# Two-layer graph network: normalized adjacency convolution, then masked eight-head attention

A Trainium2 kernel in raw Bass, and a series of changes to it. Each change is traced through the code, then its result is given.

layer0_and_diagonal normalizes T tiles of x on VectorE and ScalarE, transposes and multiplies them by w0 on TensorE as high and low float16 parts, and then multiplies each transposed adjacency tile by the stored support. A second normalization follows, and GpSimd adds x1 to give the rows that are stored as the output. VectorE also counts adjacency entries equal to one, and attention_layer runs only if the count is positive; without any such entry the softmax puts all weight on the diagonal, which the first pass has already written. attention_layer projects keys and queries, scores each tile for eight heads in PSUM, averages the softmaxes into factor, transposes it into score and multiplies by h2. Semaphores order every engine, with two slots for most buffers in the first layer and single wide buffers carved from x1 in the second.

## The inputs

The reference program's inputs, by name, type and shape:

~~~text
x: float32 [3327, 512]
adj: float32 [3327, 3327]
L0_gnn_weight: float32 [512, 512]
L0_gnn_bias: float32 [512]
L1_gnn_rel_pair_index: int32 [10000, 2]
L1_gnn_Wq: float32 [512, 512]
L1_gnn_bq: float32 [512]
L1_gnn_Wk: float32 [512, 512]
L1_gnn_bk: float32 [512]
~~~

## The kernel

This version passes the check below.

~~~python
from contextlib import ExitStack
import concourse.bass as bass
from concourse import mybir
P = 128
Q = 32
QUADS = P // Q
BANK = 512
ALU = mybir.AluOpType
ACT = mybir.ActivationFunctionType
AX = mybir.AxisListType
F32 = mybir.dt.float32
F16 = mybir.dt.float16
BF16 = mybir.dt.bfloat16
I32 = mybir.dt.int32
U32 = mybir.dt.uint32
HEADS = 8
EPS = 1e-5
MASKED = 1e30
SELF_SCORE = 1e-7
W_SCALE = 64.0
H_SCALE = 8.0
ADJ_SCALE = 256.0
SUP_SCALE = 64.0
class Tile:
    def __init__(self, half, odd):
        self.half, self.odd = half, odd
        self.n = half * 2 + odd
        self.fixed = isinstance(half, int)
    def __add__(self, k):
        return Tile(self.half + (self.odd + k) // 2, (self.odd + k) % 2)
    def within(self, a, b):
        return not self.fixed or a <= self.n < b
def fixed(n):
    return Tile(n // 2, n % 2)
def over_tiles(eng, step, first, loop, tail, end):
    for n in range(first, loop):
        step(fixed(n))
    if tail > loop:
        with eng.Fori(loop // 2, tail // 2) as i:
            step(Tile(i, 0))
            step(Tile(i, 1))
    for n in range(tail, end):
        step(fixed(n))
def wait(eng, sem, count):
    if not isinstance(count, int) or count > 0:
        eng.wait_ge(sem, count)
def row_parts(rows):
    full = rows - rows % 16
    return [(a, b) for a, b in ((0, full), (full, rows)) if b > a]
def quad_parts(last, short):
    return [(q, a, b) for q in range(QUADS) for a, b in (row_parts(short) if last and q == QUADS - 1 else [(0, Q)])]
def dram_rows(tensor, first, rows, quads, stride, col, cols):
    width = tensor.shape[1]
    return bass.AP(tensor.tensor, first * width + col, [[width, rows], [stride * width, quads], [1, cols]])
def gnn_kernel(nc, x, adj, w0, b0, pairs, wq, bq, wk, bk, out):
    N, D = x.shape
    T = -(-N // P)
    NP = T * P
    assert D == BANK and T % 2 == 0 and T >= 16 and 0 < NP - N < Q
    with ExitStack() as ctx:
        def sb(name, shape, dt):
            return ctx.enter_context(nc.sbuf_tensor(name, shape, dt))
        mem = {
            "x1": sb("x1", [P, T, D], F32),
            "sup": sb("sup", [P, T * D], F32),
            "work": sb("work", [P, 4 * NP], F32),
            "ident": sb("ident", [P, P], F32),
            "ones": sb("ones", [P, 1], F32),
            "rstd": sb("rstd", [P, T], F32),
            "nmr": sb("nmr", [P, T], F32),
            "adjT": sb("adjT", [P, NP], F32),
            "weights": sb("weights", [P, 4 * D], F32),
            "rows_out": sb("rows_out", [P, 2, D], F32),
            "h": sb("h", [P, 2, D], F32),
            "hT": sb("hT", [P, 4 * D], F16),
            "bias": sb("bias", [P, D], F32),
            "flag": sb("flag", [1, 1], I32),
        }
        psum = ctx.enter_context(nc.psum_tensor("psum", [P, 8, BANK], F32))
        layer0_and_diagonal(nc, mem, psum, x, adj, w0, b0, out)
        ones_found = nc.values_load(mem["flag"][0:1, 0:1], min_val=0, max_val=P * NP)
        with nc.If(ones_found > 0):
            attention_layer(nc, mem, psum, adj, pairs, wq, bq, wk, bk, out)
def layer0_and_diagonal(nc, mem, psum, x, adj, w0, b0, out):
    N, D = x.shape
    C = D // P
    T = -(-N // P)
    NP = T * P
    QUARTER = NP // QUADS
    SHORT = Q - (NP - N)
    HALVES = 2
    CHUNKS = 4
    CUTS = [k * T // CHUNKS for k in range(CHUNKS + 1)]
    S_STEPS = (-6, 2, T - 8, T + 1)
    M_STEPS = (-1, 2, T - 4, T)
    with ExitStack() as ctx:
        def sb(name, shape, dt):
            return ctx.enter_context(nc.sbuf_tensor(name, shape, dt))
        def sem(name):
            return ctx.enter_context(nc.semaphore(name))
        x1, ident, ones, bias = mem["x1"], mem["ident"], mem["ones"], mem["bias"]
        rstd, nmr, rows_out, h, flag = mem["rstd"], mem["nmr"], mem["rows_out"], mem["h"], mem["flag"]
        sup = [mem["sup"][:, k * T * D // 2:(k + 1) * T * D // 2].bitcast(F16)
               .rearrange("p (t d) -> p t d", d=D) for k in range(2)]
        sup_hi, sup_lo = sup
        work = mem["work"]
        adj_raw = [work[:, k * NP:(k + 1) * NP] for k in range(2)]
        at = [work[:, (2 + k) * NP:(3 + k) * NP].bitcast(F16) for k in range(2)]
        at_hi = [a[:, 0:NP] for a in at]
        at_lo = [a[:, NP:2 * NP] for a in at]
        adjT = mem["adjT"]
        w_raw = work[:, 3 * NP:3 * NP + C * D].rearrange("p (c d) -> p c d", c=C)
        w_halves = mem["weights"][:].bitcast(F16)
        w_hi = w_halves[:, 0:C * D].rearrange("p (c d) -> p c d", c=C)
        w_lo = w_halves[:, C * D:2 * C * D].rearrange("p (c d) -> p c d", c=C)
        hT_hi = mem["hT"][:, 0:2 * D].rearrange("p (k d) -> p k d", k=2)
        hT_lo = mem["hT"][:, 2 * D:4 * D].rearrange("p (k d) -> p k d", k=2)
        bn6 = sb("bn6", [P, 2, 6], F32)
        mv = sb("mv", [P, 2, 2], F32)
        ve = sb("ve", [P, 2], F32)
        sd = sb("sd", [P, 2], F32)
        r0 = sb("r0", [P, 2], F32)
        r1 = sb("r1", [P, 2], F32)
        ones_seen = sb("ones_seen", [P, T * HALVES], F32)
        held = sb("held", [P, 1], F32)
        ones_of_row = sb("ones_of_row", [P, 1], F32)
        ps_hT, ps_sup, ps_acc = ([psum[:, b + k, :] for k in range(2)] for b in (0, 2, 4))
        ps_flag = psum[0:1, 6, 0:1]
        is_one = psum[:, 0:4, :].rearrange("p b n -> p (b n)")[:, 0:NP // HALVES]
        x_in = [sem(f"x_in{q}") for q in range(QUADS)]
        adj_in = [sem(f"adj_in{k}") for k in range(2)]
        stored = [sem(f"stored{k}") for k in range(2)]
        w_in = sem("w_in")
        bias_in = sem("bias_in")
        padded = sem("padded")
        blank = sem("blank")
        ident_done = sem("ident_done")
        ones_done = sem("ones_done")
        w_hi_done = sem("w_hi_done")
        w_lo_done = sem("w_lo_done")
        linked = sem("linked")
        var_done = sem("var_done")
        root_done = sem("root_done")
        stat_done = sem("stat_done")
        h_done = sem("h_done")
        hT_done = sem("hT_done")
        hhi_done = sem("hhi_done")
        hlo_done = sem("hlo_done")
        sup_done = sem("sup_done")
        shi_done = sem("shi_done")
        slo_done = sem("slo_done")
        bias_added = sem("bias_added")
        adjT_done = sem("adjT_done")
        ahi_done = sem("ahi_done")
        alo_done = sem("alo_done")
        counted = sem("counted")
        acc_done = sem("acc_done")
        x1_done = sem("x1_done")
        h2_done = sem("h2_done")
        rows_done = sem("rows_done")
        row_ones = sem("row_ones")
        all_ones = sem("all_ones")
        flag_done = sem("flag_done")
        block = ctx.enter_context(nc.Block())
        def last(t):
            return t.fixed and t.n == T - 1
        def adj_parts(t):
            if not last(t):
                return [(q, 0, QUADS, 0, Q) for q in range(QUADS)]
            return [(q, first, n, a, b) for q in range(QUADS)
                    for first, n, a, b in [(0, QUADS - 1, 0, Q)] + [(QUADS - 1, 1, a, b) for a, b in row_parts(SHORT)]]
        def made(t):
            return t.n + CHUNKS
        def adj_landed(t):
            before = t.half * 16 * QUADS
            return before + 16 * len(adj_parts(t))
        @block.sync
        def _(sp):
            def load_x(t):
                for q in range(QUADS):
                    wait(sp, x_in[q], t.half * 16)
                    here = x[bass.ds(q * QUARTER + t.n * Q, 2 * Q), :] if not (last(t + 1) and q == QUADS - 1) else None
                    if here is not None:
                        sp.dma_start(x1[q * Q:(q + 1) * Q, bass.ds(t.n, 2), :],
                                     here.rearrange("(t i) d -> i t d", i=Q)).then_inc(x_in[q], 16)
                        continue
                    sp.wait_ge(padded, 1)
                    for tile, a, b in [(t.n, 0, Q)] + [(t.n + 1, a, b) for a, b in row_parts(SHORT)]:
                        first = q * QUARTER + tile * Q
                        sp.dma_start(x1[q * Q + a:q * Q + b, tile, :],
                                     x[first + a:first + b, :]).then_inc(x_in[q], 16)
            load_x(fixed(0))
            sp.dma_start(bias[:], b0.rearrange("(a d) -> a d", a=1).broadcast_to([P, D])).then_inc(bias_in, 16)
            with sp.Fori(1, T // 2 - 1) as i:
                load_x(Tile(i, 0))
            load_x(fixed(T - 2))
            def load_adj(t):
                for q, first, n, a, b in adj_parts(t):
                    cols = QUARTER if q < QUADS - 1 else N - q * QUARTER
                    dst = adj_raw[t.odd].rearrange("p (r c) -> p r c", r=QUADS)[q * Q + a:q * Q + b,
                                                                                 first:first + n, 0:cols]
                    sp.dma_start(dst, dram_rows(adj, first * QUARTER + t.n * Q + a, b - a, n, QUARTER,
                                                q * QUARTER, cols)).then_inc(adj_in[t.odd], 16)
            def store(t):
                sp.wait_ge(rows_done, t.n + 1)
                for q, a, b in quad_parts(last(t), SHORT):
                    sp.dma_start(out[bass.ds(q * QUARTER + t.n * Q + a, b - a), :],
                                 rows_out[q * Q + a:q * Q + b, t.odd, :]).then_inc(stored[t.odd], 16)
            sp.wait_ge(padded, 1)
            load_adj(fixed(0))
            load_adj(fixed(1))
            def step(m):
                if m.within(-1, T - 3):
                    sp.wait_ge(counted, (m.n + 2) * HALVES)
                    load_adj(m + 3)
                if m.within(1, T):
                    store(m + -1)
            over_tiles(sp, step, *M_STEPS)
            store(fixed(T - 1))
            sp.wait_ge(stored[0], 16 * QUADS * (T // 2))
            sp.wait_ge(stored[1], 16 * (QUADS * (T // 2 - 1) + len(quad_parts(True, SHORT))))
        @block.gpsimd
        def _(pool):
            nc.gpsimd.memset(ident[:], 0.0).then_inc(blank, 1)
            pool.wait_ge(blank, 1)
            nc.gpsimd.affine_select(out=ident[:], in_=ident[:], compare_op=ALU.not_equal, fill=1.0, base=0,
                                    pattern=[[-1, P]], channel_multiplier=1).then_inc(ident_done, 1)
            pool.wait_ge(bias_in, 16)
            def add_bias(t):
                pool.wait_ge(h_done, t.n + 1)
                nc.gpsimd.tensor_tensor(x1[:, t.n, :], x1[:, t.n, :], bias[:], ALU.add).then_inc(bias_added, 1)
            def add_rows(t):
                pool.wait_ge(h2_done, t.n + 1)
                nc.gpsimd.tensor_tensor(rows_out[:, t.odd, :], rows_out[:, t.odd, :], x1[:, t.n, :],
                                        ALU.add).then_inc(rows_done, 1)
            over_tiles(pool, add_bias, 0, 0, T, T)
            over_tiles(pool, add_rows, 0, 0, T, T)
        @block.scalar
        def _(act):
            act.dma_start(w_raw, w0.rearrange("(c p) n -> p c n", p=P)).then_inc(w_in, 16)
            def root(n, count):
                act.wait_ge(var_done, count)
                nc.scalar.activation(sd[:, 0:n], ve[:, 0:n], ACT.Sqrt).then_inc(root_done, 1)
            def normalize(t):
                act.wait_ge(stat_done, t.half + 1)
                wait(act, hT_done, t.n - 1)
                nc.scalar.activation(h[:, t.odd, :], x1[:, t.n, :], ACT.Relu, bias=nmr[:, bass.ds(t.n, 1)],
                                     scale=rstd[:, bass.ds(t.n, 1)]).then_inc(h_done, 1)
            def h_high(t):
                act.wait_ge(hT_done, t.n + 1)
                wait(act, sup_done, t.n - 1)
                nc.scalar.activation(hT_hi[:, t.odd, :], ps_hT[t.odd], ACT.Copy,
                                     scale=H_SCALE).then_inc(hhi_done, 1)
            def sup_high(t):
                act.wait_ge(sup_done, t.n + 1)
                nc.scalar.activation(sup_hi[:, t.n, :], ps_sup[t.odd], ACT.Copy,
                                     scale=SUP_SCALE / (W_SCALE * H_SCALE)).then_inc(shi_done, 1)
            def adj_high(t):
                act.wait_ge(adjT_done, made(t))
                wait(act, acc_done, t.n - 1)
                nc.scalar.activation(at_hi[t.odd], adjT[:], ACT.Copy, scale=ADJ_SCALE).then_inc(ahi_done, 1)
            def adj_high_chunk(k):
                cols = slice(CUTS[k] * P, CUTS[k + 1] * P)
                act.wait_ge(adjT_done, k + 1)
                nc.scalar.activation(at_hi[0][:, cols], adjT[:, cols], ACT.Copy, scale=ADJ_SCALE).then_inc(ahi_done, 1)
            def step(s):
                if s.within(-1, T - 1):
                    h_high(s + 1)
                if s.odd == 0 and s.within(-4, T - 4):
                    root(2, s.half + 3)
                if s.within(1, T + 1):
                    sup_high(s + -1)
                if s.within(-3, T - 3):
                    normalize(s + 3)
                if s.fixed and s.n == -1:
                    act.wait_ge(w_in, 16)
                    for c in range(C):
                        nc.scalar.activation(w_hi[:, c, :], w_raw[:, c, :], ACT.Copy,
                                             scale=W_SCALE).then_inc(w_hi_done, 1)
                if s.fixed and T - 4 <= s.n < T:
                    adj_high_chunk(s.n - (T - 4))
            over_tiles(act, step, *S_STEPS)
            def normalize_x1(t):
                act.wait_ge(stat_done, T // 2 + t.n + 1)
                wait(act, stored[t.odd], t.half * 16 * QUADS)
                nc.scalar.activation(rows_out[:, t.odd, :], x1[:, t.n, :], ACT.Relu,
                                     bias=nmr[:, bass.ds(t.n, 1)],
                                     scale=rstd[:, bass.ds(t.n, 1)]).then_inc(h2_done, 1)
            def step2(m):
                if m.within(0, T - 1):
                    adj_high(m + 1)
                if m.within(1, T):
                    root(1, (m + -1).n + T // 2 + 1)
                    normalize_x1(m + -1)
            over_tiles(act, step2, *M_STEPS)
            root(1, T + T // 2)
            normalize_x1(fixed(T - 1))
        @block.vector
        def _(dve):
            def link(ins, count):
                ins.then_inc(linked, 1)
                dve.wait_ge(linked, count)
            def hold():
                nc.vector.memset(held[:], 0.0)
            def spread(t, k):
                if k == 0:
                    hold()
                return nc.vector.bn_stats(bn6[:, k, :], x1[:, t.n, :])
            def variances(ins, n, base):
                link(ins, base + 1)
                hold()
                for k in range(n):
                    ins = nc.vector.bn_aggr(mv[:, k, :], bn6[:, k, :])
                link(ins, base + 2)
                nc.vector.tensor_scalar(ve[:, 0:n], mv[:, 0:n, 1], EPS, None, ALU.add).then_inc(var_done, 1)
            def scales(first, n, base, count):
                dve.wait_ge(root_done, count)
                link(nc.vector.reciprocal(r0[:, 0:n], sd[:, 0:n]), base + 3)
                link(nc.vector.tensor_tensor(r1[:, 0:n], r0[:, 0:n], r0[:, 0:n], ALU.mult), base + 4)
                link(nc.vector.tensor_tensor(r1[:, 0:n], r1[:, 0:n], ve[:, 0:n], ALU.mult), base + 5)
                link(nc.vector.tensor_scalar(r1[:, 0:n], r1[:, 0:n], -0.5, 1.5, ALU.mult, ALU.add), base + 6)
                link(nc.vector.tensor_tensor(rstd[:, bass.ds(first.n, n)], r0[:, 0:n], r1[:, 0:n], ALU.mult),
                     base + 7)
                nc.vector.scalar_tensor_tensor(out=nmr[:, bass.ds(first.n, n)], in0=mv[:, 0:n, 0], scalar=-1.0,
                                               in1=rstd[:, bass.ds(first.n, n)], op0=ALU.mult,
                                               op1=ALU.mult).then_inc(stat_done, 1)
            LINKS = 7
            nc.vector.memset(x1[P - Q:P, T - 1, :], 0.0)
            for k in range(2):
                padding = adj_raw[k].rearrange("p (r c) -> p r c", r=QUADS)[P - Q:P, :, QUARTER - (NP - N):QUARTER]
                ins = nc.vector.memset(padding, 0.0)
            ins.then_inc(padded, 1)
            nc.vector.memset(ones[:], 1.0).then_inc(ones_done, 1)
            def h_low(t):
                dve.wait_ge(hhi_done, t.n + 1)
                nc.vector.scalar_tensor_tensor(out=hT_lo[:, t.odd, :], in0=ps_hT[t.odd], scalar=H_SCALE,
                                               in1=hT_hi[:, t.odd, :], op0=ALU.mult,
                                               op1=ALU.subtract).then_inc(hlo_done, 1)
            def sup_low(t):
                dve.wait_ge(shi_done, t.n + 1)
                nc.vector.scalar_tensor_tensor(out=sup_lo[:, t.n, :], in0=ps_sup[t.odd],
                                               scalar=SUP_SCALE / (W_SCALE * H_SCALE), in1=sup_hi[:, t.n, :],
                                               op0=ALU.mult, op1=ALU.subtract).then_inc(slo_done, 1)
            def transpose_adj(t, lo, hi):
                src = adj_raw[t.odd].rearrange("p (r b j) -> p r b j", r=QUADS, j=Q)
                dst = adjT[:].rearrange("p (b r i) -> p r b i", r=QUADS, i=Q)
                nc.vector.transpose(dst[:, :, lo:hi, :], src[:, :, lo:hi, :]).then_inc(adjT_done, 1)
            def adj_low(t):
                dve.wait_ge(ahi_done, made(t))
                nc.vector.scalar_tensor_tensor(out=at_lo[t.odd], in0=adjT[:], scalar=ADJ_SCALE, in1=at_hi[t.odd],
                                               op0=ALU.mult, op1=ALU.subtract).then_inc(alo_done, 1)
            def adj_low_chunk(k):
                cols = slice(CUTS[k] * P, CUTS[k + 1] * P)
                dve.wait_ge(ahi_done, k + 1)
                nc.vector.scalar_tensor_tensor(out=at_lo[0][:, cols], in0=adjT[:, cols], scalar=ADJ_SCALE,
                                               in1=at_hi[0][:, cols], op0=ALU.mult,
                                               op1=ALU.subtract).then_inc(alo_done, 1)
            def count_ones(t):
                for k in range(HALVES):
                    wait(dve, counted, t.n * HALVES + k)
                    nc.vector.tensor_scalar(is_one, adj_raw[t.odd][:, k * NP // 2:(k + 1) * NP // 2], 1.0, 0.0,
                                            ALU.is_equal, ALU.add,
                                            accum_out=ones_seen[:, bass.ds(t.n * HALVES + k, 1)]
                                            ).then_inc(counted, 1)
            def step(s):
                if s.within(-1, T - 1):
                    h_low(s + 1)
                if s.within(1, T + 1):
                    sup_low(s + -1)
                t = s + 6
                if s.within(-6, T - 6):
                    if s.odd == 0:
                        for q in range(QUADS):
                            dmas = 1 if not (last(t + 1) and q == QUADS - 1) else 1 + len(row_parts(SHORT))
                            dve.wait_ge(x_in[q], 16 * (t.half + dmas))
                    ins = spread(t, s.odd)
                    if s.odd == 1:
                        variances(ins, 2, t.half * LINKS)
                if s.odd == 0 and s.within(-4, T - 4):
                    pair = s + 4
                    scales(pair, 2, pair.half * LINKS, pair.half + 1)
                if s.fixed and s.n == -1:
                    for c in range(C):
                        dve.wait_ge(w_hi_done, c + 1)
                        nc.vector.scalar_tensor_tensor(out=w_lo[:, c, :], in0=w_raw[:, c, :], scalar=W_SCALE,
                                                       in1=w_hi[:, c, :], op0=ALU.mult,
                                                       op1=ALU.subtract).then_inc(w_lo_done, 1)
                if s.fixed and s.n > T - 4:
                    adj_low_chunk(s.n - (T - 4) - 1)
                if s.fixed and T - 4 <= s.n < T:
                    k = s.n - (T - 4)
                    if k == 0:
                        dve.wait_ge(adj_in[0], adj_landed(fixed(0)))
                    transpose_adj(fixed(0), CUTS[k], CUTS[k + 1])
            over_tiles(dve, step, *S_STEPS)
            def links_before(t):
                return (t.n + T // 2) * LINKS
            def finish(t):
                dve.wait_ge(acc_done, t.n + 1)
                nc.vector.scalar_tensor_tensor(out=x1[:, t.n, :], in0=ps_acc[t.odd],
                                               scalar=1.0 / (ADJ_SCALE * SUP_SCALE), in1=x1[:, t.n, :],
                                               op0=ALU.mult, op1=ALU.add).then_inc(x1_done, 1)
                dve.wait_ge(x1_done, t.n + 1)
                variances(spread(t, 0), 1, links_before(t))
            dve.wait_ge(bias_added, T)
            dve.wait_ge(slo_done, T)
            def step2(m):
                if m.within(1, T):
                    finish(m + -1)
                if m.within(0, T - 1):
                    adj_low(m + 1)
                if m.within(1, T):
                    t = m + -1
                    scales(t, 1, links_before(t), t.n + T // 2 + 1)
                if m.fixed and m.n == -1:
                    count_ones(fixed(0))
                if m.within(-1, T - 2):
                    t = m + 2
                    dve.wait_ge(adj_in[t.odd], adj_landed(t))
                    dve.wait_ge(alo_done, made(t + -1))
                    transpose_adj(t, 0, T)
                    count_ones(t)
                if m.fixed and m.n == T - 2:
                    dve.wait_ge(counted, T * HALVES)
                    nc.vector.tensor_reduce(ones_of_row[:], ones_seen[:], AX.X, ALU.add).then_inc(row_ones, 1)
                if m.fixed and m.n == T - 1:
                    dve.wait_ge(all_ones, 1)
                    nc.vector.tensor_copy(flag[0:1, 0:1], ps_flag).then_inc(flag_done, 1)
            over_tiles(dve, step2, *M_STEPS)
            t = fixed(T - 1)
            finish(t)
            scales(t, 1, links_before(t), T + T // 2)
        @block.tensor
        def _(pe):
            def transpose_h(t):
                pe.wait_ge(h_done, t.n + 1)
                wait(pe, hlo_done, t.n - 1)
                for c in range(C):
                    mm = nc.tensor.transpose(ps_hT[t.odd][:, c * P:(c + 1) * P], h[:, t.odd, c * P:(c + 1) * P],
                                             ident[:])
                mm.then_inc(hT_done, 1)
            def times_w(t):
                pe.wait_ge(hlo_done, t.n + 1)
                wait(pe, slo_done, t.n - 1)
                for c in range(C):
                    if t.fixed and t.n == 0:
                        pe.wait_ge(w_lo_done, c + 1)
                    hi, lo = (v[:, t.odd, c * P:(c + 1) * P] for v in (hT_hi, hT_lo))
                    nc.tensor.matmul(ps_sup[t.odd], hi, w_hi[:, c, :], start=(c == 0), stop=False)
                    nc.tensor.matmul(ps_sup[t.odd], hi, w_lo[:, c, :], start=False, stop=False)
                    mm = nc.tensor.matmul(ps_sup[t.odd], lo, w_hi[:, c, :], start=False, stop=(c == C - 1))
                mm.then_inc(sup_done, 1)
            def times_support(t):
                wait(pe, x1_done, t.n - 1)
                pe.wait_ge(ahi_done, made(t))
                for j in range(T):
                    hi = at_hi[t.odd][:, j * P:(j + 1) * P]
                    nc.tensor.matmul(ps_acc[t.odd], hi, sup_hi[:, j, :], start=(j == 0), stop=False)
                    nc.tensor.matmul(ps_acc[t.odd], hi, sup_lo[:, j, :], start=False, stop=False)
                pe.wait_ge(alo_done, made(t))
                for j in range(T):
                    lo = at_lo[t.odd][:, j * P:(j + 1) * P]
                    mm = nc.tensor.matmul(ps_acc[t.odd], lo, sup_hi[:, j, :], start=False, stop=(j == T - 1))
                mm.then_inc(acc_done, 1)
            pe.wait_ge(ident_done, 1)
            def step(s):
                if s.within(-1, T - 1):
                    transpose_h(s + 1)
                if s.within(0, T):
                    times_w(s)
            over_tiles(pe, step, *S_STEPS)
            pe.wait_ge(slo_done, T)
            def step2(m):
                if m.within(0, T):
                    times_support(m)
                if m.fixed and m.n == T - 2:
                    pe.wait_ge(ones_done, 1)
                    pe.wait_ge(row_ones, 1)
                    nc.tensor.matmul(ps_flag, ones_of_row[:], ones[:], start=True, stop=True).then_inc(all_ones, 1)
            over_tiles(pe, step2, *M_STEPS)
def attention_layer(nc, mem, psum, adj, pairs, wq, bq, wk, bk, out):
    N, D = out.shape
    C = D // P
    T = -(-N // P)
    NP = T * P
    QUARTER = NP // QUADS
    SHORT = Q - (NP - N)
    DK = D // HEADS
    E = pairs.shape[0]
    EROWS = max(r for r in range(1, P + 1) if E % r == 0)
    ECOLS = E // EROWS
    COLS = [(c, min(BANK, NP - c)) for c in range(0, NP, BANK)]
    assert N * N < 1 << 24
    assert DK == 64
    with ExitStack() as ctx:
        def sb(name, shape, dt):
            return ctx.enter_context(nc.sbuf_tensor(name, shape, dt))
        def sem(name):
            return ctx.enter_context(nc.semaphore(name))
        x1, ident, ones = mem["x1"], mem["ident"], mem["ones"]
        rstd, nmr = mem["rstd"], mem["nmr"]
        h2 = mem["sup"][:].rearrange("p (t d) -> p t d", d=D)
        kT = mem["work"][:].rearrange("p (c n) -> p c n", c=C)
        wkT = mem["weights"][:, 0:C * D].rearrange("p (c d) -> p c d", c=C)
        wqT = mem["adjT"][:, 0:C * D].rearrange("p (c d) -> p c d", c=C)
        w_rows = mem["rows_out"][:, 0, :]
        result = mem["rows_out"][:, 1, :]
        h2_tile = mem["h"][:, 0, :]
        x1_tile = mem["h"][:, 1, :]
        h2T = mem["hT"][:, 0:2 * D].bitcast(F32)
        qT = mem["hT"][:, 2 * D:4 * D].bitcast(F32)
        wide = [x1[:].rearrange("p t d -> p (t d)")[:, k * NP:(k + 1) * NP] for k in range(4)]
        bias_of, scale_of, score, factor = wide
        off_diag = mem["bias"][:, 0:P]
        diag = mem["bias"][:, P:2 * P]
        bqT = sb("bqT", [P, C], F32)
        bkT = sb("bkT", [P, C], F32)
        pair_ids = sb("pair_ids", [EROWS, ECOLS, 2], I32)
        places = sb("places", [EROWS, ECOLS], U32)
        place = sb("place", [EROWS, 1], U32)
        held = sb("held_scatter", [P, 1], F32)
        top = sb("top", [P, 1], F32)
        minus_top = sb("minus_top", [P, 1], F32)
        total = sb("total", [P, 1], F32)
        share = sb("share", [P, 1], F32)
        x1_dram = nc.dram_tensor("x1_tiles", [P, T * D], F32).ap()
        listed_dram = nc.dram_tensor("listed_pairs", [N * N, 1], F32).ap()
        listed_rows = listed_dram.rearrange("(r c) a -> r (c a)", c=N)
        ps_T, ps_P, ps_O = (psum[:, b, :] for b in (0, 1, 4))
        ps_S = [psum[:, 2 + k, :] for k in range(2)]
        small_in = sem("small_in")
        x1_saved = sem("x1_saved")
        w_rows_in = sem("w_rows_in")
        wT_done = sem("wT_done")
        wT_kept = sem("wT_kept")
        h2_made = sem("h2_made")
        h2_kept = sem("h2_kept")
        h2T_done = sem("h2T_done")
        h2T_kept = sem("h2T_kept")
        k_done = sem("k_done")
        k_kept = sem("k_kept")
        wide_clear = sem("wide_clear")
        zeros_stored = sem("zeros_stored")
        places_done = sem("places_done")
        place_done = sem("place_done")
        scattered = sem("scattered")
        diag_blank = sem("diag_blank")
        diag_done = sem("diag_done")
        tile_in = sem("tile_in")
        q_tile = sem("q_tile")
        qh_done = sem("qh_done")
        qh_kept = sem("qh_kept")
        q_done = sem("q_done")
        q_kept = sem("q_kept")
        chain = sem("chain")
        dots_done = sem("dots_done")
        dots_used = sem("dots_used")
        top_done = sem("top_done")
        exp_done = sem("exp_done")
        factor_done = sem("factor_done")
        meanT_done = sem("meanT_done")
        product_done = sem("product_done")
        result_done = sem("result_done")
        result_stored = sem("result_stored")
        def dots(head, k):
            return ps_S[(head * len(COLS) + k) % 2]
        def of_tile(array, t):
            return array.rearrange("p (r c) -> p r c", r=QUADS)[:, :, bass.ds(t * Q, Q)]
        def quads(array):
            return array.rearrange("p (r i) -> p r i", r=QUADS)
        LOADS = 2 * QUADS + 1
        block = ctx.enter_context(nc.Block())
        @block.sync
        def _(sp):
            sp.dma_start(pair_ids[:], pairs.rearrange("(p c) k -> p c k", p=EROWS)).then_inc(small_in, 16)
            for k in range(C):
                sp.dma_start(bqT[:, k:k + 1], bq.rearrange("(c p a) -> c p a", p=P, a=1)[k]).then_inc(small_in, 16)
                sp.dma_start(bkT[:, k:k + 1], bk.rearrange("(c p a) -> c p a", p=P, a=1)[k]).then_inc(small_in, 16)
            sp.dma_start(x1_dram, x1[:].rearrange("p t d -> p (t d)")).then_inc(x1_saved, 16)
            for n in range(2 * C):
                w = wk if n < C else wq
                wait(sp, wT_done, n)
                sp.dma_start(w_rows, w[(n % C) * P:(n % C + 1) * P, :]).then_inc(w_rows_in, 16)
            sp.wait_ge(wide_clear, 1)
            with sp.Fori(0, T - 1) as t:
                sp.dma_start(listed_rows[bass.ds(t * P, P), :], score[:, 0:N]).then_inc(zeros_stored, 16)
            sp.dma_start(listed_rows[(T - 1) * P:N, :], score[0:N - (T - 1) * P, 0:N]).then_inc(zeros_stored, 16)
            sp.wait_ge(zeros_stored, 16 * T)
            sp.wait_ge(scattered, 16 * ECOLS)
            def tile(t, last):
                wait(sp, result_done, t)
                for q, a, b in quad_parts(last, SHORT):
                    at, to = bass.ds(q * QUARTER + t * Q + a, b - a), slice(q * Q + a, q * Q + b)
                    sp.dma_start(bias_of[to, 0:N], adj[at, :]).then_inc(tile_in, 16)
                    sp.dma_start(scale_of[to, 0:N], listed_rows[at, :]).then_inc(tile_in, 16)
                sp.dma_start(x1_tile, x1_dram[:, bass.ds(t * D, D)]).then_inc(tile_in, 16)
                sp.wait_ge(result_done, t + 1)
                for q, a, b in quad_parts(last, SHORT):
                    sp.dma_start(out[bass.ds(q * QUARTER + t * Q + a, b - a), :],
                                 result[q * Q + a:q * Q + b, :]).then_inc(result_stored, 16)
            tile(0, False)
            with sp.Fori(1, T - 1) as t:
                tile(t, False)
            tile(T - 1, True)
            sp.wait_ge(result_stored, 16 * (QUADS * (T - 1) + len(quad_parts(True, SHORT))))
        @block.gpsimd
        def _(pool):
            nc.gpsimd.memset(off_diag, 1.0)
            nc.gpsimd.memset(diag, 0.0).then_inc(diag_blank, 1)
            pool.wait_ge(diag_blank, 1)
            for block_, fill in ((off_diag, 0.0), (diag, SELF_SCORE)):
                ins = nc.gpsimd.affine_select(out=block_, in_=block_, compare_op=ALU.not_equal, fill=fill, base=0,
                                              pattern=[[-1, P]], channel_multiplier=1)
            ins.then_inc(diag_done, 1)
            pool.wait_ge(places_done, 1)
            pool.wait_ge(zeros_stored, 16 * T)
            def scatter(j):
                wait(pool, scattered, j * 16)
                nc.gpsimd.tensor_copy(place[:], places[:, bass.ds(j, 1)]).then_inc(place_done, 1)
                pool.wait_ge(place_done, j + 1)
                nc.gpsimd.tensor_tensor(held[:], ones[:], ones[:], ALU.mult)
                nc.gpsimd.indirect_dma_start(out=listed_dram, in_=ones[0:EROWS, :], in_offset=None,
                                             out_offset=bass.IndirectOffsetOnAxis(ap=place[:], axis=0)
                                             ).then_inc(scattered, 16)
            scatter(0)
            if ECOLS > 1:
                with pool.Fori(1, ECOLS) as j:
                    scatter(j)
        @block.scalar
        def _(act):
            def make_h2(t):
                wait(act, h2T_done, t)
                wait(act, h2_kept, t)
                nc.scalar.activation(h2_tile, x1[:, t, :], ACT.Relu, bias=nmr[:, bass.ds(t, 1)],
                                     scale=rstd[:, bass.ds(t, 1)]).then_inc(h2_made, 1)
                act.wait_ge(h2_made, t + 1)
                nc.scalar.activation(h2[:, t, :], h2_tile, ACT.Copy).then_inc(h2_kept, 1)
            make_h2(0)
            with act.Fori(1, T) as t:
                make_h2(t)
            def tile(t):
                act.wait_ge(qh_done, t)
                nc.scalar.activation(h2_tile, h2[:, t, :], ACT.Copy).then_inc(q_tile, 1)
                for head in range(HEADS):
                    act.wait_ge(top_done, t * HEADS + head + 1)
                    nc.scalar.activation(score[:, :], score[:, :], ACT.Exp, bias=minus_top[:], scale=1.0,
                                         accum_out=total[:]).then_inc(exp_done, 1)
            act.wait_ge(h2T_done, T)
            act.wait_ge(h2_kept, T)
            with act.Fori(0, T) as t:
                tile(t)
        @block.vector
        def _(dve):
            for n in range(2 * C):
                dve.wait_ge(wT_done, n + 1)
                wT, oc = (wkT, n) if n < C else (wqT, n - C)
                nc.vector.tensor_copy(wT[:, :, oc * P:(oc + 1) * P],
                                      ps_T.rearrange("p (c n) -> p c n", c=C)).then_inc(wT_kept, 1)
            dve.wait_ge(small_in, 16 * (1 + 2 * C))
            nc.vector.scalar_tensor_tensor(out=places[:], in0=pair_ids[:, :, 0], scalar=float(N),
                                           in1=pair_ids[:, :, 1], op0=ALU.mult, op1=ALU.add).then_inc(places_done, 1)
            def keep_k(t):
                dve.wait_ge(h2T_done, t + 1)
                wait(dve, k_done, t)
                nc.vector.tensor_copy(h2T, ps_T).then_inc(h2T_kept, 1)
                dve.wait_ge(k_done, t + 1)
                for c in range(C):
                    ins = nc.vector.tensor_scalar(of_tile(kT[:, c, :], t), quads(ps_P[:, c * P:(c + 1) * P]),
                                                  bkT[:, c:c + 1], None, ALU.add)
                ins.then_inc(k_kept, 1)
            keep_k(0)
            with dve.Fori(1, T) as t:
                keep_k(t)
            dve.wait_ge(x1_saved, 16)
            dve.wait_ge(h2_kept, T)
            nc.vector.memset(x1[:], 0.0).then_inc(wide_clear, 1)
            dve.wait_ge(zeros_stored, 16 * T)
            dve.wait_ge(diag_done, 1)
            LINKS = 5 + HEADS * 4
            def tile(t, loads):
                made = [0]
                def link(ins):
                    made[0] += 1
                    ins.then_inc(chain, 1)
                    dve.wait_ge(chain, t * LINKS + made[0])
                dve.wait_ge(qh_done, t + 1)
                wait(dve, q_done, t)
                nc.vector.tensor_copy(h2T, ps_T).then_inc(qh_kept, 1)
                dve.wait_ge(q_done, t + 1)
                wait(dve, dots_done, t * HEADS * len(COLS))
                for c in range(C):
                    ins = nc.vector.tensor_scalar(qT[:, c * P:(c + 1) * P], ps_P[:, c * P:(c + 1) * P],
                                                  bqT[:, c:c + 1], None, ALU.add)
                ins.then_inc(q_kept, 1)
                dve.wait_ge(tile_in, loads)
                link(nc.vector.tensor_scalar(bias_of, bias_of, 1.0, None, ALU.is_equal))
                link(nc.vector.scalar_tensor_tensor(out=scale_of, in0=scale_of, scalar=float(DK) ** -0.5,
                                                    in1=bias_of, op0=ALU.mult, op1=ALU.mult))
                link(nc.vector.tensor_scalar(bias_of, bias_of, -1.0, MASKED, ALU.add, ALU.mult))
                own_scale, own_bias = of_tile(scale_of, t), of_tile(bias_of, t)
                nc.vector.tensor_tensor(own_scale, own_scale, quads(off_diag), ALU.mult)
                link(nc.vector.tensor_tensor(own_bias, own_bias, quads(off_diag), ALU.mult))
                link(nc.vector.tensor_tensor(own_bias, own_bias, quads(diag), ALU.add))
                for head in range(HEADS):
                    for k, (c, n) in enumerate(COLS):
                        dve.wait_ge(dots_done, (t * HEADS + head) * len(COLS) + k + 1)
                        ins = nc.vector.tensor_tensor(score[:, c:c + n], dots(head, k)[:, 0:n], scale_of[:, c:c + n],
                                                      ALU.mult)
                        ins.then_inc(dots_used, 1)
                    dve.wait_ge(dots_used, (t * HEADS + head + 1) * len(COLS))
                    link(nc.vector.tensor_tensor(score, score, bias_of, ALU.add))
                    link(nc.vector.tensor_reduce(top[:], score, AX.X, ALU.max))
                    nc.vector.tensor_scalar(minus_top[:], top[:], -1.0, None, ALU.mult).then_inc(top_done, 1)
                    dve.wait_ge(exp_done, t * HEADS + head + 1)
                    link(nc.vector.reciprocal(share[:], total[:]))
                    link(nc.vector.tensor_scalar(share[:], share[:], 1.0 / HEADS, None, ALU.mult))
                    if head == 0:
                        ins = nc.vector.tensor_scalar(factor, score, share[:], None, ALU.mult)
                    else:
                        ins = nc.vector.scalar_tensor_tensor(out=factor, in0=score, scalar=share[:], in1=factor,
                                                             op0=ALU.mult, op1=ALU.add)
                    ins.then_inc(factor_done, 1)
                    dve.wait_ge(factor_done, t * HEADS + head + 1)
                nc.vector.transpose(score.rearrange("p (b r i) -> p r b i", r=QUADS, i=Q),
                                    factor.rearrange("p (r b j) -> p r b j", r=QUADS, j=Q)).then_inc(meanT_done, 1)
                dve.wait_ge(product_done, t + 1)
                wait(dve, result_stored, t * 16 * QUADS)
                nc.vector.tensor_tensor(result, ps_O, x1_tile, ALU.add).then_inc(result_done, 1)
            tile(0, 16 * LOADS)
            with dve.Fori(1, T - 1) as t:
                tile(t, (t + 1) * 16 * LOADS)
            tile(T - 1, 16 * (LOADS * (T - 1) + 2 * len(quad_parts(True, SHORT)) + 1))
        @block.tensor
        def _(pe):
            for n in range(2 * C):
                pe.wait_ge(w_rows_in, 16 * (n + 1))
                wait(pe, wT_kept, n)
                for c in range(C):
                    mm = nc.tensor.transpose(ps_T[:, c * P:(c + 1) * P], w_rows[:, c * P:(c + 1) * P], ident[:])
                mm.then_inc(wT_done, 1)
            pe.wait_ge(wT_kept, 2 * C)
            def transpose_h2(done):
                for c in range(C):
                    mm = nc.tensor.transpose(ps_T[:, c * P:(c + 1) * P], h2_tile[:, c * P:(c + 1) * P], ident[:])
                mm.then_inc(done, 1)
            def project(wT, done):
                for c in range(C):
                    for k in range(C):
                        mm = nc.tensor.matmul(ps_P[:, c * P:(c + 1) * P], wT[:, k, c * P:(c + 1) * P],
                                              h2T[:, k * P:(k + 1) * P], start=(k == 0), stop=(k == C - 1))
                mm.then_inc(done, 1)
            def keys(t):
                pe.wait_ge(h2_made, t + 1)
                wait(pe, h2T_kept, t)
                transpose_h2(h2T_done)
                pe.wait_ge(h2T_kept, t + 1)
                wait(pe, k_kept, t)
                project(wkT, k_done)
            keys(0)
            with pe.Fori(1, T) as t:
                keys(t)
            pe.wait_ge(k_kept, T)
            pe.wait_ge(h2_kept, T)
            def tile(t):
                pe.wait_ge(q_tile, t + 1)
                wait(pe, qh_kept, t)
                transpose_h2(qh_done)
                pe.wait_ge(qh_kept, t + 1)
                wait(pe, q_kept, t)
                project(wqT, q_done)
                pe.wait_ge(q_kept, t + 1)
                for head in range(HEADS):
                    c, lanes = head * DK // P, slice(head * DK % P, head * DK % P + DK)
                    for k, (col, n) in enumerate(COLS):
                        wait(pe, dots_used, (t * HEADS + head) * len(COLS) + k - 1)
                        nc.tensor.matmul(dots(head, k)[:, 0:n], qT[lanes, c * P:(c + 1) * P],
                                         kT[lanes, c, col:col + n], start=True, stop=True).then_inc(dots_done, 1)
                pe.wait_ge(meanT_done, t + 1)
                wait(pe, result_done, t)
                for j in range(T):
                    mm = nc.tensor.matmul(ps_O, score[:, j * P:(j + 1) * P], h2[:, j, :], start=(j == 0),
                                          stop=(j == T - 1))
                mm.then_inc(product_done, 1)
            tile(0)
            with pe.Fori(1, T) as t:
                tile(t)
_INS = ['x', 'adj', 'L0_gnn_weight', 'L0_gnn_bias', 'L1_gnn_rel_pair_index', 'L1_gnn_Wq', 'L1_gnn_bq',
        'L1_gnn_Wk', 'L1_gnn_bk']
def kernel(**inputs):
    import numpy as _np
    import concourse.bacc as _bacc
    from concourse import mybir as _mybir
    from concourse.bass_utils import run_bass_kernel_spmd as _run
    nc = _bacc.Bacc("TRN2", target_bir_lowering=False, num_devices=1)
    arrays, args = {}, []
    for name in _INS:
        a = _np.ascontiguousarray(inputs[name])
        arrays[f"in_{name}_dram"] = a
        args.append(nc.dram_tensor(f"in_{name}_dram", a.shape, _mybir.dt.from_np(a.dtype), kind="ExternalInput").ap())
    args.append(nc.dram_tensor("out_0_dram", inputs['x'].shape, _mybir.dt.float32, kind="ExternalOutput").ap())
    gnn_kernel(nc, *args)
    r = _run(nc, [arrays], core_ids=[0])
    return r.results[0]["out_0_dram"]
~~~

## The check

Each version is built for the chip and then run in the instruction-level simulator with its race detector on. The run must end, and the outputs must be finite and agree with the reference within bounds. A version can fail by a data race (a PSUM bank conflict among them), a semaphore race, a deadlock, NaN or inf, wrong values, a read of memory that it has not written, or a refusal by the build. The simulator fills memory that was never written with NaN and refuses most reads of bytes that still belong to an earlier tile.

## Change 1, to the kernel above

This one passes the check and is taken as given; a later change starts from it.

~~~diff
--- before.py
+++ after.py
@@ -526,7 +526,7 @@
         x1_dram = nc.dram_tensor("x1_tiles", [P, T * D], F32).ap()
         listed_dram = nc.dram_tensor("listed_pairs", [N * N, 1], F32).ap()
         listed_rows = listed_dram.rearrange("(r c) a -> r (c a)", c=N)
-        ps_T, ps_P, ps_O = (psum[:, b, :] for b in (0, 1, 4))
+        ps_T, ps_P, ps_M, ps_O = (psum[:, b, :] for b in (0, 1, 4, 5))
         ps_S = [psum[:, 2 + k, :] for k in range(2)]
         small_in = sem("small_in")
         x1_saved = sem("x1_saved")
@@ -559,6 +559,8 @@
         exp_done = sem("exp_done")
         factor_done = sem("factor_done")
         meanT_done = sem("meanT_done")
+        meanT_kept = sem("meanT_kept")
+        mean_used = sem("mean_used")
         product_done = sem("product_done")
         result_done = sem("result_done")
         result_stored = sem("result_stored")
~~~

## Change 2, to the kernel above

~~~diff
--- before.py
+++ after.py
@@ -489,6 +489,7 @@
     E = pairs.shape[0]
     EROWS = max(r for r in range(1, P + 1) if E % r == 0)
     ECOLS = E // EROWS
+    GROUPS = [(b, min(BANK // P, T - b)) for b in range(0, T, BANK // P)]
     COLS = [(c, min(BANK, NP - c)) for c in range(0, NP, BANK)]
     assert N * N < 1 << 24
     assert DK == 64
@@ -511,6 +512,7 @@
         qT = mem["hT"][:, 2 * D:4 * D].bitcast(F32)
         wide = [x1[:].rearrange("p t d -> p (t d)")[:, k * NP:(k + 1) * NP] for k in range(4)]
         bias_of, scale_of, score, factor = wide
+        factor_blocks = factor.rearrange("p (b r j) -> p r b j", r=QUADS, j=Q)
         off_diag = mem["bias"][:, 0:P]
         diag = mem["bias"][:, P:2 * P]
         bqT = sb("bqT", [P, C], F32)
@@ -559,6 +561,7 @@
         exp_done = sem("exp_done")
         factor_done = sem("factor_done")
         meanT_done = sem("meanT_done")
+        meanT_kept = sem("meanT_kept")
         product_done = sem("product_done")
         result_done = sem("result_done")
         result_stored = sem("result_stored")
@@ -714,15 +717,19 @@
                     dve.wait_ge(exp_done, t * HEADS + head + 1)
                     link(nc.vector.reciprocal(share[:], total[:]))
                     link(nc.vector.tensor_scalar(share[:], share[:], 1.0 / HEADS, None, ALU.mult))
-                    if head == 0:
-                        ins = nc.vector.tensor_scalar(factor, score, share[:], None, ALU.mult)
-                    else:
-                        ins = nc.vector.scalar_tensor_tensor(out=factor, in0=score, scalar=share[:], in1=factor,
-                                                             op0=ALU.mult, op1=ALU.add)
+                    for r in range(QUADS):
+                        prob, mean = score[:, r * QUARTER:(r + 1) * QUARTER], factor_blocks[:, r]
+                        prob = prob.rearrange("p (b j) -> p b j", j=Q)
+                        if head == 0:
+                            ins = nc.vector.tensor_scalar(mean, prob, share[:], None, ALU.mult)
+                        else:
+                            ins = nc.vector.scalar_tensor_tensor(out=mean, in0=prob, scalar=share[:], in1=mean,
+                                                                 op0=ALU.mult, op1=ALU.add)
                     ins.then_inc(factor_done, 1)
                     dve.wait_ge(factor_done, t * HEADS + head + 1)
-                nc.vector.transpose(score.rearrange("p (b r i) -> p r b i", r=QUADS, i=Q),
-                                    factor.rearrange("p (r b j) -> p r b j", r=QUADS, j=Q)).then_inc(meanT_done, 1)
+                for g, (b, n) in enumerate(GROUPS):
+                    dve.wait_ge(meanT_done, t * len(GROUPS) + g + 1)
+                    nc.vector.tensor_copy(score[:, b * P:(b + n) * P], ps_T[:, 0:n * P]).then_inc(meanT_kept, 1)
                 dve.wait_ge(product_done, t + 1)
                 wait(dve, result_stored, t * 16 * QUADS)
                 nc.vector.tensor_tensor(result, ps_O, x1_tile, ALU.add).then_inc(result_done, 1)
@@ -775,7 +782,14 @@
                         wait(pe, dots_used, (t * HEADS + head) * len(COLS) + k - 1)
                         nc.tensor.matmul(dots(head, k)[:, 0:n], qT[lanes, c * P:(c + 1) * P],
                                          kT[lanes, c, col:col + n], start=True, stop=True).then_inc(dots_done, 1)
-                pe.wait_ge(meanT_done, t + 1)
+                pe.wait_ge(factor_done, (t + 1) * HEADS)
+                for g, (b, n) in enumerate(GROUPS):
+                    wait(pe, meanT_kept, t * len(GROUPS) + g)
+                    for j in range(n):
+                        mm = nc.tensor.transpose(ps_T[:, j * P:(j + 1) * P], factor[:, (b + j) * P:(b + j + 1) * P],
+                                                 ident[:])
+                    mm.then_inc(meanT_done, 1)
+                pe.wait_ge(meanT_kept, (t + 1) * len(GROUPS))
                 wait(pe, result_done, t)
                 for j in range(T):
                     mm = nc.tensor.matmul(ps_O, score[:, j * P:(j + 1) * P], h2[:, j, :], start=(j == 0),
~~~

The change keeps factor in tile-block column order and replaces the single vector transpose of factor into score by groups of TensorE transposes through ps_T, which VectorE copies out. Two things are to be checked: whether each block of score matches the row order of h2[:, j, :] in the product, and whether meanT_done, meanT_kept and factor_done order every reuse of ps_T, factor and score.

`factor_blocks[:, r]` sends score column r * QUARTER + b * 32 + j to factor column b * 128 + r * 32 + j. `load_x` puts row r * QUARTER + b * 32 + j on partition r * 32 + j of tile b, and h2 keeps that layout. Transposing block b puts r * 32 + j on the partitions, and the copy lands at `score[:, b * P:(b + n) * P]`, so each partition meets its own row of h2.

Let G be `len(GROUPS)`. factor_done gains one per head, on the last of four writes in VectorE's strict FIFO, and TensorE waits for `(t + 1) * HEADS`. meanT_done and meanT_kept each gain G per tile. Group g waits for t * G + g copies, so ps_T is empty; group 0 also follows the wait on qh_kept. The copies follow the last head's factor_done, so score has been read. The product waits for `(t + 1) * len(GROUPS)`, and `dve.wait_ge(product_done, t + 1)` keeps the next tile off score and factor.

Verdict: it passes the check.

Result: the version passed the check.

## Change 3, on top of change 1

~~~diff
--- before.py
+++ after.py
@@ -55,11 +55,12 @@
 def gnn_kernel(nc, x, adj, w0, b0, pairs, wq, bq, wk, bk, out):
     N, D = x.shape
     T = -(-N // P)
-    NP = T * P
-    assert D == BANK and T % 2 == 0 and T >= 16 and 0 < NP - N < Q
+    LAST = N - (T - 1) * P
+    assert D == BANK and T % 2 == 0 and T >= 12 and 96 < LAST < P
     with ExitStack() as ctx:
         def sb(name, shape, dt):
             return ctx.enter_context(nc.sbuf_tensor(name, shape, dt))
+        NP = T * P
         mem = {
             "x1": sb("x1", [P, T, D], F32),
             "sup": sb("sup", [P, T * D], F32),
@@ -109,7 +110,7 @@
         at_hi = [a[:, 0:NP] for a in at]
         at_lo = [a[:, NP:2 * NP] for a in at]
         adjT = mem["adjT"]
-        w_raw = work[:, 3 * NP:3 * NP + C * D].rearrange("p (c d) -> p c d", c=C)
+        w_raw = adj_raw[1][:, 0:C * D].rearrange("p (c d) -> p c d", c=C)
         w_halves = mem["weights"][:].bitcast(F16)
         w_hi = w_halves[:, 0:C * D].rearrange("p (c d) -> p c d", c=C)
         w_lo = w_halves[:, C * D:2 * C * D].rearrange("p (c d) -> p c d", c=C)
@@ -208,6 +209,7 @@
                                  rows_out[q * Q + a:q * Q + b, t.odd, :]).then_inc(stored[t.odd], 16)
             sp.wait_ge(padded, 1)
             load_adj(fixed(0))
+            sp.wait_ge(w_lo_done, C)
             load_adj(fixed(1))
             def step(m):
                 if m.within(-1, T - 3):
@@ -282,7 +284,7 @@
             over_tiles(act, step, *S_STEPS)
             def normalize_x1(t):
                 act.wait_ge(stat_done, T // 2 + t.n + 1)
-                wait(act, stored[t.odd], t.half * 16 * QUADS)
+                wait(act, stored[t.odd], t.half * 16)
                 nc.scalar.activation(rows_out[:, t.odd, :], x1[:, t.n, :], ACT.Relu,
                                      bias=nmr[:, bass.ds(t.n, 1)],
                                      scale=rstd[:, bass.ds(t.n, 1)]).then_inc(h2_done, 1)
@@ -303,8 +305,7 @@
             def hold():
                 nc.vector.memset(held[:], 0.0)
             def spread(t, k):
-                if k == 0:
-                    hold()
+                hold()
                 return nc.vector.bn_stats(bn6[:, k, :], x1[:, t.n, :])
             def variances(ins, n, base):
                 link(ins, base + 1)
@@ -513,6 +514,7 @@
         bias_of, scale_of, score, factor = wide
         off_diag = mem["bias"][:, 0:P]
         diag = mem["bias"][:, P:2 * P]
+        meanT = mem["bias"][:, 2 * P:3 * P]
         bqT = sb("bqT", [P, C], F32)
         bkT = sb("bkT", [P, C], F32)
         pair_ids = sb("pair_ids", [EROWS, ECOLS, 2], I32)
~~~

The change places w_raw in adj_raw[1], delays load_adj(fixed(1)) until w_lo_done, lowers the stored wait in normalize_x1, calls hold() before every bn_stats, alters size asserts and names meanT. Two things are to be checked: whether t.half * 16 on stored covers every DMA reading rows_out[:, t.odd, :], and whether the w_raw load and the padding memsets touch disjoint or ordered bytes of adj_raw[1].

`quad_parts` yields four DMAs for a full tile and `store` adds 16 for each, so a tile adds 64 to `stored[t.odd]`. normalize_x1 needs t.half * 64 before it overwrites the slot, and `t.half * 16` covers a quarter of that. This fault lies in the second pass, behind `act.wait_ge(stat_done, T // 2 + t.n + 1)`.

w_raw is now columns 0 to 2047 of adj_raw[1] on all partitions. The k = 1 padding memset writes partitions 96 to 127, the last NP - N columns of each QUARTER. `assert N * N < 1 << 24` holds T to 32, so QUARTER is at most 1024 and the first padded run lies inside w_raw. ScalarE's first instruction starts the load; VectorE issues the memset behind two others with no wait, and only `act.wait_ge(w_in, 16)` observes the load.

The writes are a data race: a late memset zeroes weights. It is met before the repeated hold() calls, whose second write of held also lacks a wait.

Verdict: it fails with a data race.

Result: the version failed with a data race.

~~~text
RaceCondition: Single-core race (core 0)
WRITE(work) without proper synchronization with prior op WRITE(work) that updates w_in to 16, but this WRITE only waited on w_in >= 0. The prior op is SDMA packets on HWDGE queue of Activation (qActDynamicHW) engines 0,1,2,3,4,5,6,7,8,9,10,11,12,13,14,15 (#0 on engine 0).
Prior Instruction I-415 : ACT DMACopy out=[dt.float32@work_set+3328:[[13312, 128], [512, 4], [1, 512]]] in=[dt.float32@in_L0_gnn_weight_dram_set:[[512, 128], [65536, 4], [1, 512]]] queue=qActDynamicHW mode=Copy oob_is_err=True cce_op=AluOpType.bypass single_packet=False ant_dge_precooked=True  update:S[w_in]+=16
Current Instruction I-726 : DVE Memset out=[dt.float32@work_set+1282111:[[13312, 32], [832, 4]]] mode=Const constant=0  update:S[padded]++1
~~~

## Change 4, to the kernel above

~~~diff
--- before.py
+++ after.py
@@ -419,6 +419,8 @@
                     dve.wait_ge(adj_in[t.odd], adj_landed(t))
                     dve.wait_ge(alo_done, made(t + -1))
                     transpose_adj(t, 0, T)
+                    if m.fixed and m.n == -1:
+                        count_ones(fixed(0))
                     count_ones(t)
                 if m.fixed and m.n == T - 2:
                     dve.wait_ge(counted, T * HALVES)
@@ -430,6 +432,10 @@
             t = fixed(T - 1)
             finish(t)
             scales(t, 1, links_before(t), T + T // 2)
+            dve.wait_ge(h2_done, T)
+            dve.wait_ge(rows_done, T - 1)
+            nc.vector.tensor_tensor(rows_out[:, t.odd, :], rows_out[:, t.odd, :], x1[:, t.n, :],
+                                    ALU.add).then_inc(rows_done, 1)
         @block.tensor
         def _(pe):
             def transpose_h(t):
@@ -452,8 +458,14 @@
                 mm.then_inc(sup_done, 1)
             def times_support(t):
                 wait(pe, x1_done, t.n - 1)
-                pe.wait_ge(ahi_done, made(t))
+                first = t.fixed and t.n == 0
+                if not first:
+                    pe.wait_ge(ahi_done, made(t))
                 for j in range(T):
+                    if first and j in CUTS:
+                        pe.wait_ge(ahi_done, CUTS.index(j) + 1)
+                    if first and j >= T - 2:
+                        pe.wait_ge(slo_done, j + 1)
                     hi = at_hi[t.odd][:, j * P:(j + 1) * P]
                     nc.tensor.matmul(ps_acc[t.odd], hi, sup_hi[:, j, :], start=(j == 0), stop=False)
                     nc.tensor.matmul(ps_acc[t.odd], hi, sup_lo[:, j, :], start=False, stop=False)
~~~

The change adds a count_ones(fixed(0)) call after the first transpose_adj of step2, a VectorE addition of x1 into the last rows_out tile, and finer ahi_done and slo_done waits in times_support. Two things are to be checked: whether the last rows_out tile receives x1 once, ordered against add_rows and store, and whether counted still equals HALVES per tile where load_adj and count_ones wait on it.

`over_tiles(pool, add_rows, 0, 0, T, T)` adds x1 to all T tiles on GpSimd, tile T - 1 included, and takes rows_done to T. The new VectorE addition waits for h2_done at T and for rows_done at T - 1, not T, so that tile receives x1 twice, with the two additions unordered. This fault stands at the end of VectorE's queue in this layer.

At m.n = -1 the existing `count_ones(fixed(0))` runs first. Its k = 1 half waits for counted at 1, writes is_one and takes counted to 2. VectorE then waits on adj_in[1] and on alo_done at CHUNKS, whose increments come from adj_low_chunk earlier in its queue, and transposes tile 1. The new call's k = 0 half asks for `t.n * HALVES + k` = 0, so `wait` emits nothing.

That half writes is_one again while no wait covers the k = 1 half's write: a data race. The second call also lifts counted to 4 for tile 0, so later load_adj waits pass two early, but only after its own increments.

Verdict: it fails with a data race.

Result: the version failed with a data race.

~~~text
RaceCondition: Single-core race (core 0)
WRITE(psum) without proper synchronization with prior op WRITE(psum) which is DVE instruction #239, but this WRITE is only synchronized with DVE instructions through #238.
Prior Instruction I-1055 : DVE TensorScalarPtr wait:S[counted]>=1 out=[dt.float32@psum_set:[[4096, 128], [1, 1664]], dt.float32@ones_seen_set+1:[[52, 128], [1, 1]]] in=[dt.float32@work_set+1664:[[13312, 128], [1, 1664]], 1, 0] op0=AluOpType.is_equal reverse0=False op1=AluOpType.add reverse1=False apply_transpose=False is_tensor_scalar_addr=False is_scalar_tensor_tensor=False is_tensor_tensor_scan=False negate_second_output=False  update:S[counted]++1
[cut]
~~~
